# A change to a kernel

A Trainium2 kernel in raw Bass. Each change is traced through the code before it is run; then its result is given, and at the end why.

## The inputs

From the reference program:

~~~python
kernel_name = 'mk_gnn_preln_d4_gnn_r32_cd4fd2'
~~~

The reference program's inputs, by name, type and shape:

~~~text
x: float32 [3125, 64]
src: int32 [53125]
dst: int32 [53125]
edge_attr_64: float32 [53125, 64]
edge_weight: float32 [53125]
L1_gnn_W: float32 [64, 64]
L1_gnn_b: float32 [64]
L2_gnn_W_self: float32 [64, 64]
L2_gnn_W_neigh: float32 [64, 64]
L3_gnn_msg_W1: float32 [192, 128]
L3_gnn_msg_b1: float32 [128]
L3_gnn_msg_W2: float32 [128, 64]
L3_gnn_msg_b2: float32 [64]
L3_gnn_node_W1: float32 [128, 128]
L3_gnn_node_b1: float32 [128]
L3_gnn_node_W2: float32 [128, 64]
L3_gnn_node_b2: float32 [64]
L3_gnn_ln_scale: float32 [64]
L3_gnn_ln_offset: float32 [64]
~~~

## The kernel

This version passes the check below. Parts that the changes do not touch are left out, as marked.

~~~python
from contextlib import ExitStack
import concourse.bass as bass
from concourse import mybir
F32 = mybir.dt.float32
F16 = mybir.dt.float16
BF16 = mybir.dt.bfloat16
I32 = mybir.dt.int32
ALU = mybir.AluOpType
ACT = mybir.ActivationFunctionType
AX = mybir.AxisListType
N = 3125
E = 53125
D = 64
HID = 128
P = 128
NC = -(-N // P)
NPAD = NC * P
LASTN = N - (NC - 1) * P
T = -(-E // P)
FULL = E // P
TAIL = E - FULL * P
G = 4
Q = 4
IT = T // (G * Q)
ROUNDS = -(-NC // 4)
LAST_GROUP = T // G - 1
LAST_EDGES = E - LAST_GROUP * G * P
EPS = 1e-5
W = 128
assert T == G * Q * IT
WIDE = -(-N // 16) * 16
LAST_ROWS = WIDE - (NC - 1) * P
PAIRS = T // 2
PW = 20
PC = NC * PW
PS = 8
ITB = PAIRS // PS
AW = N - 1 + PW
KC = 20
SUB, KS = 32, 6
SUBS = P // SUB
KD = SUBS * KS
TK = T + KC
LOW = 2048.0
NOWHERE = 4000
NO_KEY = 512
GW = 42
RP = 3 * GW
SPAN = 4 * P
HIGH = -(-N // SPAN)
MADE = (1, 3)
SCALE = 1024.0
GROUPS = T // G
EARLY = 3 * 4 * P + 12
HALVES = (slice(0, 12), slice(12, NC))
PIECES = (slice(0, 7), slice(7, 13), slice(13, 19), slice(19, NC))
BANKS = tuple(slice(4 * k, min(4 * k + 4, NC)) for k in range(ROUNDS))
THR = SUBS * NC
FILLS = 10
IT1 = 12
NB = (T - IT1 * Q * G) // (2 * PS)
T1 = IT1 * Q * G
SC = PS * PW
SS = 16
KEYS = 3224
# ... lines 66 to 68 left out
GP = 125
PASS_DEG, PASS_L0, PASS_L1, PASS_L2, PASS_L3 = 0, 1, 4, 5, 6
NPASS = 7
def general_path(nc, sem, base_row, x, src, dst, edge_attr, edge_weight, w1, b1, w2s, w2n, mw1, mb1, mw2, mb2,
                 nw1, nb1, nw2, nb2, ln_scale, ln_offset, out):
    with ExitStack() as ctx:
        def sb(name, shape, dt=F32):
            return ctx.enter_context(nc.sbuf_tensor(name, shape, dt))
        table = nc.dram_tensor("general_table", [N, D], F32, kind="Internal").ap()
        pr_table = nc.dram_tensor("general_pr_table", [N + W, HID], F32, kind="Internal").ap()
        drel_flat = nc.dram_tensor("general_drel_flat", [T * P], F32, kind="Internal").ap()
# ... lines 80 to 130 left out
        X = sb("general_X", [P, Q, G, 2 * D])
# ... lines 132 to 140 left out
        big = ctx.enter_context(nc.psum_tensor("general_big", [P, 4, 512], F32))
        seg = ctx.enter_context(nc.psum_tensor("general_seg", [P, 4, 512], F32))
# ... lines 143 to 241 left out
            def powers(k):
                pool.wait_ge(rstd_in, k)
                pool.tensor_tensor(st_b[:, :], st_a[:, :], neg_half[0:GP, :], ALU.pow).then_inc(rstd_out, 1)
            def gathers(g):
                pool.wait_ge(table_stored, 16 * (g + 1))
                with pool.Fori(0, IT) as it:
                    for q in range(Q):
                        pool.wait_ge(idx_ready[q], g * IT + it + 1)
                        pool.wait_ge(seg_done[q], 1 + (g + 1) * IT + it)
                        pool.sem_inc(gathers_begun, 1)
                        for j in range(G):
                            pool.indirect_dma_start(
                                out=X[:, q, j, 0:D], out_offset=None, in_=table,
                                in_offset=bass.IndirectOffsetOnAxis(ap=idx[:, q, j:j + 1], axis=0)).then_inc(gathered[q], 16)
# ... lines 256 to 268 left out
        def evacuate_h(act, layer):
            for k in range(ROUNDS):
                chunks = min(4, NC - 4 * k)
                act.wait_ge(ev(f"h_ps_{layer}"), k + 1)
                nc.scalar.copy(h_t[:, 4 * k:4 * k + chunks, :],
                               seg[0:D, k % 4, 0:chunks * GP].rearrange("d (c p) -> d c p", p=GP)).then_inc(ev(f"h_t_{layer}"), 1)
# ... lines 275 to 277 left out
            def copy_idx(n, g, it, q):
                act.wait_ge(seg_done[q], 1 + n)
                nc.scalar.copy(idx[:, q, :], src_i[:, bass.ds(it * (Q * G) + q * G, G)]).then_inc(idx_ready[q], 1)
# ... lines 281 to 334 left out
            def edge_pass(n0, lhs, more=None):
                with pe.Fori(0, IT) as it:
                    for q in range(Q):
                        more(it, q)
                        pe.wait_ge(onehot_ready[q], n0 + it + 1)
                        pe.wait_ge(acc_step, n0 * (Q * G) + it * (Q * G) + (q + 1) * G)
                        for j in range(G):
                            a = lhs(q, j)
                            op = nc.tensor.matmul(seg[0:a.shape[1], q, j * W:(j + 1) * W], a, onehot[:, q, j, :],
                                                  start=True, stop=True)
                        op.then_inc(seg_done[q], 1)
            def wait_rows(g):
                def f(it, q):
                    pe.wait_ge(gathered[q], 16 * G * (g * IT + it + 1))
                return f
            def wait_ow(it, q):
                pe.wait_ge(ev(f"ow_ready{q}"), it + 1)
            def turn_acc(name):
                pe.wait_ge(acc_step, Q * G + turn_acc.passes * T)
                for c in range(NC):
                    op = nc.tensor.transpose(big_nodes[:, c, :], acc_t[:, c:N:NC], ident[0:D, 0:D])
                op.then_inc(ev(name), 1)
            def turn_h(layer):
                pe.wait_ge(ev(f"h_{layer}"), 1)
                for k in range(ROUNDS):
                    if k >= 4:
                        pe.wait_ge(ev(f"h_t_{layer}"), k - 3)
                    for c in range(4 * k, min(4 * k + 4, NC)):
                        op = nc.tensor.transpose(seg[0:D, k % 4, (c % 4) * GP:(c % 4 + 1) * GP], hs[:, c, :], ident[0:GP, 0:GP])
                    op.then_inc(ev(f"h_ps_{layer}"), 1)
# ... lines 365 to 480 left out
        def on_vector(dve):
# ... lines 482 to 484 left out
            def link(op):
                links[0] += 1
                op.then_inc(dve_chain, 1)
                dve.wait_ge(dve_chain, links[0])
            def per_node(v):
                return v[:, :].rearrange("p (c a) -> p c a", a=1).broadcast_to([GP, NC, D])
            def per_feature(v):
                return v[0:GP, :].rearrange("p (a d) -> p a d", a=1).broadcast_to([GP, NC, D])
            def invsqrt():
                pows[0] += 1
                dve.wait_ge(rstd_out, pows[0])
            def normalize(dst_, src_):
                link(dve.tensor_reduce(st_a[:, :], src_, AX.X, ALU.add))
                link(dve.tensor_scalar(st_c[:, :], st_a[:, :], 1.0 / D, None, ALU.mult))
                link(dve.tensor_tensor(dst_, src_, per_node(st_c), ALU.subtract))
                link(dve.tensor_tensor(tmp[:, :, :], dst_, dst_, ALU.mult))
                link(dve.tensor_reduce(st_c[:, :], tmp[:, :, :], AX.X, ALU.add))
                dve.tensor_scalar(st_a[:, :], st_c[:, :], 1.0 / D, EPS, ALU.mult, ALU.add).then_inc(rstd_in, 1)
                invsqrt()
                link(dve.tensor_tensor(dst_, dst_, per_node(st_b), ALU.mult))
            def pre_ln():
                normalize(hs[:, :, :], xs[:, :, :])
                link(dve.tensor_scalar(hs[:, :, :], hs[:, :, :], 0.0, None, ALU.max))
            def clear_acc():
                link(dve.memset(acc_t[:, :], 0.0))
            def edge_pass(n, weighted=False, acc=acc_t, rows=D, l3=False):
                with dve.Fori(0, IT) as it:
# ... lines 512 to 525 left out
                    for q in range(Q):
                        base = it * (Q * G) + q * G
                        bank = q % 2 if l3 else q
                        _, nodes = nc.values_load_multi_w_load_instructions(
                            base_row[0:1, bass.ds(base, G)], engines=[dve.engine], min_val=0, max_val=N - 1,
                            skip_runtime_bounds_check_because="dst holds node numbers")
                        dve.wait_ge(seg_done[q], 1 + n * IT + it + 1)
                        for j in range(G):
                            dve.wait_ge(acc_step, Q * G + n * T + base + j)
                            window = acc[:, bass.ds(nodes[j], W)]
                            dve.tensor_tensor(window, window, seg[0:rows, bank, j * W:(j + 1) * W], ALU.add).then_inc(acc_step, 1)
            dve.wait_ge(ld_edges, 9 * 16)
            dve.tensor_copy(src_t[:, :, :], raw_src[:, :, :]).then_inc(ev("src_t_ready"), 1)
# ... lines 539 to 628 left out
def dense_path(nc, sem, base_row, pair_row, x, src, dst, edge_attr, edge_weight, w1, b1, w2s, w2n, mw1, mb1, mw2, mb2,
               nw1, nb1, nw2, nb2, ln_scale, ln_offset, out):
    with ExitStack() as ctx:
        def sb(name, shape, dt=F32):
            return ctx.enter_context(nc.sbuf_tensor(name, shape, dt))
        table = nc.dram_tensor("table", [NPAD, D], F32, kind="Internal").ap()
        pr_table = nc.dram_tensor("pr_table", [NPAD, 3 * HID], BF16, kind="Internal").ap()
        table_nodes = table.rearrange("(c p) d -> p c d", p=P)
        drel_flat = nc.dram_tensor("drel_flat", [T * P], F32, kind="Internal").ap()
        A = sb("A", [P, NC, AW], F16)
        a_words = A[:, :, :].rearrange("p s d -> p (s d)").bitcast(F32)
        carved = {"prep": 0, "l3": 0}
        def carve(phase, n):
            at = carved[phase]
            carved[phase] = at + n
            assert at + n <= NC * AW // 2
            return a_words[:, at:at + n]
# ... lines 646 to 661 left out
        row_of = sb("row_of", [P, 1])
        iota_8 = sb("iota_8", [P, P, 8], F16)
        iota_r = sb("iota_r", [P, PC], F16)
        chunk_start = sb("chunk_start", [P, NC])
# ... lines 666 to 720 left out
        X = carve("l3", Q * G * 2 * D).rearrange("p (q j d) -> p q j d", q=Q, j=G)
# ... lines 722 to 756 left out
        spill = nc.dram_tensor("spilled_adjacency", [P, NC - SS, AW], F16, kind="Internal").ap()
        place = [0]
        def carve1(n):
            at = place[0]
            place[0] = at + n
            assert at + n <= (NC - SS) * AW // 2
            return spilled_words[:, at:at + n]
# ... lines 764 to 771 left out
        big = ctx.enter_context(nc.psum_tensor("big", [P, 4, 512], F32))
        seg = ctx.enter_context(nc.psum_tensor("seg", [P, 4, 512], F32))
# ... lines 774 to 780 left out
        window_built, window_kept = sem("window_built"), sem("window_kept")
# ... lines 782 to 804 left out
        def round_nodes(n, k):
            return big[:, (n * ROUNDS + k) % 4, 0:4 * D].rearrange("p (c d) -> p c d", d=D)
# ... lines 807 to 809 left out
        def pr_round(k):
            chunks = min(4, NC - 4 * k)
            return big[:, k % 4, 0:chunks * HID].rearrange("p (c h) -> p c h", h=HID)
        def per_node(v):
            return v[:, :].rearrange("p (c a) -> p c a", a=1).broadcast_to([P, NC, D])
        def load_nodes(eng, row, at, n, top):
            _, v = nc.values_load_multi_w_load_instructions(
                row[0:1, bass.ds(at, n)], engines=[eng.engine], min_val=0, max_val=top,
                skip_runtime_bounds_check_because="node or tile numbers, bounded where they were made")
            return v
        def load_rows(eng, raw, flat):
            raw = raw.rearrange("p (c e) -> p c e", e=P)
            eng.dma_start(raw[:, 0:3, :], flat[0:3 * P * P].rearrange("(c p e) -> p c e", p=P, e=P)).then_inc(ld_edges, 16)
            eng.dma_start(raw[0:FULL - 3 * P, 3, :], flat[3 * P * P:FULL * P].rearrange("(p e) -> p e", e=P)).then_inc(ld_edges, 16)
            eng.dma_start(raw[FULL - 3 * P:T - 3 * P, 3, 0:TAIL], flat[FULL * P:E].rearrange("(p e) -> p e", p=1)).then_inc(ld_edges, 16)
# ... lines 825 to 839 left out
        def early_done(eng):
            eng.wait_ge(ld_edges, 13 * 16)
            eng.wait_ge(bases_loaded, 8 * 16)
            eng.wait_ge(ld_x, 32)
            eng.wait_ge(ld_w, 16 * 4)
            eng.wait_ge(fills, FILLS)
# ... lines 846 to 922 left out
        def pad_edges(pool):
# ... lines 924 to 934 left out
            for tile, pattern, per_partition in (
                    (starts, [[SUB, THR]], 0), (iota_p[:, :], [[1, 1]], 1), (iota_8[:, :, :], [[1, P], [0, 8]], 0),
                    (iota_43[:, :], [[1, 1]], 43), (iota_r[:, :], [[1, PC]], 0), (chunk_start[:, :], [[P, NC]], 0)):
                pool.iota(tile, pattern, base=0, channel_multiplier=per_partition,
# ... lines 939 to 943 left out
            def pool_link(op):
                pool_links[0] += 1
                op.then_inc(pool_chain, 1)
                pool.wait_ge(pool_chain, pool_links[0])
# ... lines 948 to 960 left out
            def rows_summed(it, q):
                pool.wait_ge(seg_done[q], 1 + it)
            def rows_transposed(it, q):
                pool.wait_ge(transposed[q % 2], 1 + 2 * it + q // 2)
# ... lines 965 to 985 left out
            pool.sem_inc(ev("w_parts_ready"), 1)
# ... lines 987 to 989 left out
            def chunk_distance(c):
                firsts = load_nodes(pool, first_row, c * SUBS, SUBS, T)
                pool.wait_ge(hot_d_ready, c)
                for u in range(SUBS):
                    pool.tensor_tensor(rel[:, u * KS:(u + 1) * KS], dst_c[:, bass.ds(firsts[u], KS)],
                                       chunk_start[:, bass.ds(c, 1)].broadcast_to([P, KS]), ALU.subtract).then_inc(ev("rel_ready"), 1)
                pool.wait_ge(hot_d_used, c)
                for u in range(SUBS):
                    pool.tensor_copy(w_near[:, u * KS:(u + 1) * KS, :], w_parts[:, bass.ds(firsts[u], KS), :]).then_inc(ev("w_near_ready"), 1)
# ... lines 999 to 1006 left out
            def one_step(it, s, first, last):
                for lag, f in stages:
                    if first <= s - lag < last:
                        f(it + (s - lag) // Q, (s - lag) % Q)
            for s in range(peeled * Q):
                one_step(0, s, 0, GROUPS)
            with eng.Fori(peeled, IT) as it:
                for s in range(Q):
                    one_step(it, s, -longest, Q)
            for s in range(longest):
                one_step(IT, s, -longest, 0)
        def copy_idx(it, q):
            nc.scalar.copy(idx[:, q, :], src_i[:, bass.ds(it * (Q * G) + q * G, G)]).then_inc(idx_ready[q], 1)
        def on_scalar(act):
            for free in x_t_ready + hid_ready + msg_ready:
                act.sem_inc(free, 1)
            act.sem_inc(window_kept, 4)
            act.wait_ge(ld_edges, 13 * 16)
            nc.scalar.copy(dst_t, raw_dst).then_inc(ev("dst_t_ready"), 1)
            act.wait_ge(ev("src_lo_ready"), 1)
            nc.scalar.copy(key_l_t, src_lo).then_inc(ev("key_l_t_ready"), 1)
            nc.scalar.copy(src_t, raw_src).then_inc(ev("src_t_ready"), 1)
            for n, b, t in ((5, 4, drel[:, :]), (6, 6, wcol[:, :])):
                act.wait_ge(ev("cols_ps"), n)
                nc.scalar.copy(t, banks[b][:, 0:TK]).then_inc(ev("edge_cols"), 1)
            act.wait_ge(ev("w2_ps"), 1)
            nc.scalar.copy(w2_t[:, :], banks[7][:, 0:D]).then_inc(ev("edge_cols"), 1)
            act.wait_ge(ev("centred0"), 1)
            nc.scalar.activation(cur[:, :, :], total, ACT.Square).then_inc(ev("squares0"), 1)
            act.wait_ge(ev("edges_cleared"), 1)
            def keep_windows(it, degrees):
                bases = load_nodes(act, pair_row, it * PS, PS, N - 1)
                for k in range(PS):
                    act.wait_ge(window_built, it * PS + (PS + 1 + k))
                    act.wait_ge(window_kept, it * PS + (k + 4))
                    nc.scalar.copy(A[:, :, bass.ds(bases[k], PW)],
                                   big[:, k % 4, 0:PC].rearrange("p (s d) -> p s d", d=PW)).then_inc(window_kept, 1)
                    if degrees and k == PS - 2:
                        act.wait_ge(hot_d_used, it)
                        nc.scalar.copy(deg[:, bass.ds(it - 1, 1), :], seg[:, 0:1, 0:4]).then_inc(ev("deg_kept"), 1)
            keep_windows(0, False)
            with act.Fori(1, ITB) as it:
                keep_windows(it, True)
            act.wait_ge(ev("w_parts_ready"), 1)
            nc.scalar.copy(src_i[:, :], banks[5][:, 0:TK]).then_inc(ev("src_kept"), 1)
            def copy_sums(n):
                for k in range(ROUNDS):
                    cols = min(4 * P, WIDE - 4 * k * P)
                    act.wait_ge(ev("sums_ps"), n * ROUNDS + k + 1)
                    if n * ROUNDS + k >= 2:
                        act.wait_ge(ev("sums_nodes"), n * ROUNDS + k - 1)
                    nc.scalar.copy(sums_t[:, k % 2, 0:cols], seg[:, 2 + k % 2, 0:cols]).then_inc(ev("sums_t"), 1)
            for n in range(3):
                copy_sums(n)
            act.wait_ge(ev("src_kept"), 1)
            for q in range(Q):
                copy_idx(0, q)
            for k in range(ROUNDS):
                n = min(4, NC - 4 * k) * P
                act.wait_ge(ev("conv1_ps"), k + 1)
                nc.scalar.copy(acc_t[:, 4 * k * P:4 * k * P + n], seg[0:D, k % 2, 0:n]).then_inc(ev("conv1_t"), 1)
            def next_idx1(it, q):
                act.wait_ge(seg_done[q], 1 + it)
                copy_idx(it, q)
            def keep_block(b, buf, more):
                if not (isinstance(b, int) and b < 2):
                    act.wait_ge(ev("applied"), b - 1)
                for k in range(PS):
                    act.wait_ge(window_built, b * PS + (ITB * PS + PS + 1 + k))
                    nc.scalar.copy(stage1[:, buf, :, k * PW:(k + 1) * PW],
                                   big[:, k % 4, 0:PC].rearrange("p (s d) -> p s d", d=PW)).then_inc(window_kept, 1)
                    if k % 2:
                        more(b, k // 2)
            def idx_behind(b, q):
                if q:
                    if not (isinstance(b, int) and (b < 2 or b - 1 >= IT1)):
                        next_idx1(b - 1, q - 1)
                elif not (isinstance(b, int) and b < 3):
                    next_idx1(b - 2, Q - 1)
            for b in range(4):
                keep_block(b, b % 2, idx_behind)
            with act.Fori(2, NB // 2 - 1) as bb:
                for u in range(2):
                    keep_block(bb * 2 + u, u, idx_behind)
            for b in range(NB - 2, NB):
                keep_block(b, b % 2, idx_behind)
            for q in range(Q):
                act.wait_ge(seg_done[q], 1 + IT1)
                copy_idx(0, q)
            copy_sums(3)
            for k in range(ROUNDS):
                n = min(4, NC - 4 * k) * P
                act.wait_ge(ev("h_ps_L2"), k + 1)
                if k >= 2:
                    act.wait_ge(ev("turn2_used"), k - 1)
                nc.scalar.copy(turn2_ring[:, k % 2, 0:n], seg[:, k % 2, 0:n]).then_inc(ev("h_t_L2"), 1)
            for k in range(ROUNDS):
                n = min(4, NC - 4 * k) * P
                act.wait_ge(ev("h_ps_L3"), k + 1)
                nc.scalar.copy(h_t[:, 4 * k * P:4 * k * P + n], seg[D:2 * D, k % 4, 0:n]).then_inc(ev("h_t_L3"), 1)
            def pr_cols(k):
                return slice(4 * k, min(4 * k + 4, NC))
            for k in range(ROUNDS + 1):
                if k < ROUNDS:
                    act.wait_ge(ev("pr_ps"), k + 1)
                    nc.scalar.copy(pr_parts[:, pr_cols(k), 0, :], pr_round(k)).then_inc(ev("pr_high"), 1)
                if k:
                    act.wait_ge(ev("pr_copied"), k)
                    nc.scalar.copy(pr_parts[:, pr_cols(k - 1), 1, :], pr_rest[:, pr_cols(k - 1), :]).then_inc(ev("pr_middle"), 1)
            act.wait_ge(ld_l3, 15 * 16)
            def next_idx(it, q):
                if isinstance(it, int) and it == 0:
                    return
                act.wait_ge(transposed[q % 2], 1 + 2 * it + q // 2)
                copy_idx(it, q)
            def copy_rows(it, q):
                r, k = q % 2, it * 2 + q // 2
                act.wait_ge(transposed[r], k + 3)
                act.wait_ge(hid_done[r], k + 2)
                nc.scalar.copy(x_t[:, r, :], big[:, r, :]).then_inc(x_t_ready[r], 1)
            def hidden(it, q):
                r, k = q % 2, it * 2 + q // 2
                act.wait_ge(hid_done[r], k + 3)
                act.wait_ge(msg_done[r], k + 1)
                nc.scalar.activation(hid_t[:, r, :], big[:, 2 + r, :], ACT.Relu, bias=mb1_sb).then_inc(hid_ready[r], 1)
            def message(it, q):
                r, k = q % 2, it * 2 + q // 2
                act.wait_ge(msg_done[r], k + 2)
                if q >= 2:
                    act.wait_ge(seg_done[q - 2], 2 + IT1 + it)
                else:
                    act.wait_ge(seg_done[q + 2], 1 + IT1 + it)
                nc.scalar.activation(msg[:, r, :, :], seg[:, 2 + r, 0:G * D].rearrange("p (j d) -> p j d", d=D),
                                     ACT.Relu).then_inc(msg_ready[r], 1)
            steps(act, [(0, next_idx), (3, copy_rows), (4, hidden), (5, message)])
            for k in range(ROUNDS):
                n = min(4, NC - 4 * k) * P
                act.wait_ge(ev("y1_ps"), k + 1)
                if k >= 2:
                    act.wait_ge(ev("y1_used"), k - 1)
                nc.scalar.activation(y1_t[:, k % 2, 0:n], seg[:, k % 4, 0:n], ACT.Relu, bias=nb1_sb).then_inc(ev("y1_ready"), 1)
        def on_tensor(pe):
            for free in seg_done + hid_done + msg_done:
                pe.sem_inc(free, 1)
            for free in hid_done:
                pe.sem_inc(free, 1)
            pe.sem_inc(rows_made, 2)
            pe.sem_inc(window_built, PS)
            for free in transposed:
                pe.sem_inc(free, 2)
            pe.wait_ge(fills, FILLS)
            def turn_rows0(b, t, name):
                pe.wait_ge(ev(name + "_ready"), 1)
                for c in range(4):
                    op = nc.tensor.transpose(banks[b][:, c * P:(c + 1) * P], t[:, c * P:(c + 1) * P], ident[:, :])
                op.then_inc(ev("cols_ps"), 1)
            turn_rows0(0, dst_t, "dst_t")
            turn_rows0(1, key_r_t, "key_r_t")
            turn_rows0(2, key_l_t, "key_l_t")
            turn_rows0(3, key_b_t, "key_b_t")
            pe.wait_ge(ev("below_ready"), 1)
            for c in range(4):
                op = nc.tensor.matmul(banks[7][0:1, P:P + THR], ones[:, :], below[:, c * THR:(c + 1) * THR], start=(c == 0), stop=(c == 3))
            op.then_inc(ev("counts_ps"), 1)
            turn_rows0(4, drel_t, "drel_t")
            for c in range(4):
                op = nc.tensor.transpose(banks[6][:, c * P:(c + 1) * P], raw_w[:, c * P:(c + 1) * P], ident[:, :])
            op.then_inc(ev("cols_ps"), 1)
            turn_rows0(5, src_t, "src_t")
            pe.wait_ge(ld_w, 16 * 4)
            pe.wait_ge(ev("ranges_ready"), 1)
            nc.tensor.transpose(banks[7][:, 0:D], w2_cat[:, :], ident[0:D, 0:D]).then_inc(ev("w2_ps"), 1)
            pe.wait_ge(ev("edge_cols"), 3)
            pe.wait_ge(ev("keys_ready"), 1)
            def windows(it, degrees):
                for k in range(PS):
                    h = k // 4
                    if k % 4 == 0:
                        pe.wait_ge(lanes_ready, it * 2 + (h + 1))
                    pe.wait_ge(hot_r_ready, it * PS + (k + 1))
                    pe.wait_ge(window_kept, it * PS + (k + 1))
                    for j in range(2):
                        nc.tensor.matmul(big[:, k % 4, 0:PC], hot_l[:, h, :, (2 * k + j) % 8], hot_r[:, 2 * (k % 4) + j, :],
                                         start=(j == 0), stop=(j == 1))
                    last = 2 * k - 1 if k else 15
                    nc.tensor.matmul(big[:, k % 4, 0:PC].rearrange("p (s d) -> p s d", d=PW)[:, :, 0], hot_l[:, last // 8, :, last % 8],
                                     hot_b[:, h, :, k % 4], start=False, stop=True, skip_group_check=True).then_inc(window_built, 1)
                    if degrees and k == PS - 3:
                        pe.wait_ge(hot_d_ready, it)
                        pe.wait_ge(ev("w_near_ready"), it * SUBS)
                        pe.wait_ge(ev("deg_kept"), it - 1)
                        for u in range(SUBS):
                            for t in range(u * KS, (u + 1) * KS):
                                op = nc.tensor.matmul(seg[u * SUB:(u + 1) * SUB, 0, 0:4], hot_d[:, :, t], w_near[:, t, :],
                                                      start=(t == u * KS), stop=(t == (u + 1) * KS - 1))
                        op.then_inc(hot_d_used, 1)
            windows(0, False)
            with pe.Fori(1, ITB) as it:
                windows(it, True)
            pe.wait_ge(window_kept, PAIRS + 4)
            def dense_sums(n):
                parts = x_parts[n % 2 if n < 3 else 0]
                pieces = PIECES if n in (0, 3) else BANKS
                earlier = [0, len(PIECES), len(PIECES) + ROUNDS, len(PIECES) + 2 * ROUNDS][n]
                def turn_round(k):
                    pe.wait_ge(ev("sums_t"), n * ROUNDS + k + 1)
                    if n * ROUNDS + k >= 4:
                        pe.wait_ge(ev("sums_read"), n * ROUNDS + k - 3)
                    for c in range(4 * k, min(4 * k + 4, NC)):
                        wide = min(P, WIDE - c * P)
                        op = nc.tensor.matmul(round_nodes(n, k)[0:wide, c % 4, :], sums_t[:, k % 2, (c % 4) * P:(c % 4) * P + wide], join[:, :],
                                              start=True, stop=True)
                    op.then_inc(ev("sums_nodes"), 1)
                for k in range(ROUNDS):
                    cols = min(4 * P, WIDE - 4 * k * P)
                    if n * ROUNDS + k >= 2:
                        pe.wait_ge(ev("sums_t"), n * ROUNDS + k - 1)
                    for s in range(NC):
                        if k == 0:
                            for i, piece in enumerate(pieces):
                                if s == piece.start:
                                    pe.wait_ge(ev("parts_ready"), earlier + i + 1)
                        if n == 3 and s == SS:
                            pe.wait_ge(ev(f"reloaded{k}"), 16)
                        op = nc.tensor.matmul(seg[:, 2 + k % 2, 0:cols], parts[:, s, :, :], A[:, s, 4 * k * P:4 * k * P + cols],
                                              start=(s == 0), stop=(s == NC - 1))
                    op.then_inc(ev("sums_ps"), 1)
                    if k:
                        turn_round(k - 1)
                turn_round(ROUNDS - 1)
            for n in range(3):
                dense_sums(n)
            pe.wait_ge(ev("conv1_in"), 1)
            pe.wait_ge(ev("src_kept"), 1)
            for k in range(ROUNDS):
                if k >= 2:
                    pe.wait_ge(ev("conv1_t"), k - 1)
                for c in range(4 * k, min(4 * k + 4, NC)):
                    op = nc.tensor.transpose(seg[0:D, k % 2, (c % 4) * P:(c % 4 + 1) * P], cur[:, c, :], ident[:, :])
                op.then_inc(ev("conv1_ps"), 1)
            pe.wait_ge(ev("conv1_t"), ROUNDS)
            def weigh_pairs(b, q):
                it = b + ITB
                for k in (2 * q, 2 * q + 1):
                    h = k // 4
                    if k % 4 == 0:
                        pe.wait_ge(lanes_ready, it * 2 + (h + 1))
                    pe.wait_ge(hot_r_ready, it * PS + (k + 1))
                    pe.wait_ge(window_kept, it * PS + (k + 1))
                    for j in range(2):
                        for m in range(2):
                            op = nc.tensor.matmul(big[:, k % 4, 0:PC], hot_l1[:, h, m, :, (2 * k + j) % 8], hot_r1[:, 2 * (k % 4) + j, :],
                                                  start=(j == 0 and m == 0), stop=(j == 1 and m == 1))
                    op.then_inc(window_built, 1)
            def apply_block(b, buf, q):
                if q == 0:
                    pe.wait_ge(window_kept, (b + ITB) * PS + (PS + 4))
                    if not (isinstance(b, int) and b == 0):
                        pe.wait_ge(acc_step, b * 12 - 11)
                for s in range(PIECES[q].start, PIECES[q].stop):
                    op = nc.tensor.matmul(seg[0:D, 2 + buf, 0:SC], cur[:, s, :], stage1[:, buf, s, :],
                                          start=(s == 0), stop=(s == NC - 1))
                if q == Q - 1:
                    op.then_inc(ev("applied"), 1)
            def group_sums(it, q):
                pe.wait_ge(gathered[q], (it + 1) * (16 * G))
                pe.wait_ge(onehot_ready[q], it + 1)
                pe.wait_ge(acc_step, it * 12 + (1 + (2, 3, 8, 13)[q]))
                for j in range(G):
                    op = nc.tensor.matmul(seg[0:D, q % 2, 0:GW], rows1[:, q, j, :], onehot1[:, q, j, :],
                                          start=(j == 0), stop=(j == G - 1))
                op.then_inc(seg_done[q], 1)
            for q in range(Q):
                weigh_pairs(0, q)
            for q in range(Q):
                weigh_pairs(1, q)
                apply_block(0, 0, q)
            with pe.Fori(1, NB // 2) as bb:
                for u in range(2):
                    for q in range(Q):
                        weigh_pairs(bb * 2 + u, q)
                        apply_block(bb * 2 + (u - 1), (u + 1) % 2, q)
                        group_sums(bb * 2 + (u - 2), q)
            for q in range(Q):
                apply_block(NB - 1, (NB - 1) % 2, q)
            pe.wait_ge(acc_step, Q + SUMS1)
            for c in range(NC):
                op = nc.tensor.matmul(big_nodes[:, c, :], acc_t[:, c * P:(c + 1) * P], w1_sb[:, :], start=True, stop=True)
                if c % 8 == 7 or c == NC - 1:
                    op.then_inc(ev("conv1_out"), 1)
            dense_sums(3)
            pe.wait_ge(ev("nb_ready"), 1)
            for k in range(ROUNDS + 1):
                if k < ROUNDS:
                    if k >= 2:
                        pe.wait_ge(ev("h_t_L2"), k - 1)
                    for c in range(4 * k, min(4 * k + 4, NC)):
                        op = nc.tensor.transpose(seg[:, k % 2, (c % 4) * P:(c % 4 + 1) * P], h_nb[:, c, :], ident[:, :])
                    op.then_inc(ev("h_ps_L2"), 1)
                if k >= 1:
                    pe.wait_ge(ev("h_t_L2"), k)
                    for c in range(4 * k - 4, min(4 * k, NC)):
                        op = nc.tensor.matmul(big_nodes[:, c, :], turn2_ring[:, (k - 1) % 2, (c % 4) * P:(c % 4 + 1) * P], w2_t[:, :],
                                              start=True, stop=True)
                    op.then_inc(ev("turn2_used"), 1)
            pe.wait_ge(ev("h_L3"), 1)
            for k in range(ROUNDS):
                if k >= 4:
                    pe.wait_ge(ev("h_t_L3"), k - 3)
                for c in range(4 * k, min(4 * k + 4, NC)):
                    op = nc.tensor.transpose(seg[:, k % 4, (c % 4) * P:(c % 4 + 1) * P], h_nb[:, c, :], ident[:, :])
                op.then_inc(ev("h_ps_L3"), 1)
            pe.wait_ge(ev("mw1_r_loaded"), 16)
            for k in range(ROUNDS):
                pe.wait_ge(ev("h_t_L3"), k + 1)
                if k >= 4:
                    pe.wait_ge(ev("pr_copied"), k - 3)
                for c in range(4 * k, min(4 * k + 4, NC)):
                    op = nc.tensor.matmul(big[:, k % 4, (c % 4) * HID:(c % 4 + 1) * HID], h_t[:, c * P:(c + 1) * P], mw1_r, start=True, stop=True)
                op.then_inc(ev("pr_ps"), 1)
            pe.wait_ge(ev("pr_copied"), ROUNDS)
            pe.wait_ge(ld_l3, 15 * 16)
            pe.wait_ge(ev("mb2_ready"), 1)
            def make_rows(it, q):
                if q not in MADE:
                    return
                u = q // 2
                pe.wait_ge(senders_ready, it * 2 + (u + 3))
                pe.wait_ge(rows_chosen, it * 2 + (u + 1))
                nc.tensor.matmul(made, hot_high[:, u, :], others, start=True, stop=False)
                for m in (1, 2, 3, 0):
                    held = h_parts[:, :, m::4, :]
                    for k in range(2):
                        op = nc.tensor.matmul(made[:, 0:held.shape[2] * D], hot_low[:, u, m, :], held[:, k, :, :],
                                              start=False, stop=(m == 0 and k == 1))
                op.then_inc(rows_made, 1)
            def turn_rows(it, q):
                r, k = q % 2, it * 2 + q // 2
                if q in MADE:
                    pe.wait_ge(gathered[q], it * (16 * G - 16) + (16 * G * IT1 + 16 * G - 16))
                    pe.wait_ge(rows_chosen, it * 2 + (q // 2 + 2))
                else:
                    pe.wait_ge(gathered[q], (it + (IT1 + 1)) * (16 * G))
                pe.wait_ge(edges_loaded[q], (it + 1) * 16)
                pe.wait_ge(x_t_ready[r], k + 1)
                for j in range(G):
                    op = nc.tensor.transpose(big[:, r, j * P:(j + 1) * P], X[:, q, j, :], ident[:, :])
                op.then_inc(transposed[r], 1)
            def hidden_sums(it, q):
                r, k = q % 2, it * 2 + q // 2
                pe.wait_ge(x_t_ready[r], k + 2)
                pe.wait_ge(hid_ready[r], k + 1)
                pe.wait_ge(onehot_t_ready[q], it + 1)
                pe.wait_ge(prw_loaded[q], (it + 1) * 16)
                nc.tensor.matmul(big[:, 2 + r, :], mw1_se, x_t[:, r, :], start=True, stop=False)
                nc.tensor.matmul(big[:, 2 + r, :], prw[:, q, :], onehot_t[:, q, :], start=False, stop=True).then_inc(hid_done[r], 1)
            def message_sums(it, q):
                r, k = q % 2, it * 2 + q // 2
                pe.wait_ge(hid_ready[r], k + 2)
                pe.wait_ge(msg_ready[r], k + 1)
                nc.tensor.matmul(seg[:, 2 + r, 0:G * D], ones_bf[:, :], mb2_sum, start=True, stop=True)
                for j in range(G):
                    op = nc.tensor.matmul(seg[:, 2 + r, j * D:(j + 1) * D], hid_t[:, r, j * P:(j + 1) * P],
                                          mw2_sb, start=False, stop=True, skip_group_check=True)
                op.then_inc(msg_done[r], 1)
            def window_sums(it, q):
                r, k = q % 2, it * 2 + q // 2
                pe.wait_ge(msg_ready[r], k + 2)
                pe.wait_ge(onehot_ready[q], it + (IT1 + 1))
                pe.wait_ge(acc_step, it * Q + (Q + SUMS1 + q - 1))
                for j in range(G):
                    op = nc.tensor.matmul(seg[r * D:(r + 1) * D, 0, 0:GW], msg[:, r, j, :], onehot3[:, q, j, :],
                                          start=(j == 0), stop=(j == G - 1))
                op.then_inc(seg_done[q], 1)
            pe.wait_ge(ev("h_parts_ready"), 1)
            steps(pe, [(0, make_rows), (1, turn_rows), (2, hidden_sums), (3, message_sums), (4, window_sums)])
            pe.wait_ge(acc_step, Q + SUMS1 + GROUPS)
            for k in range(ROUNDS + 1):
                if k < ROUNDS:
                    n = min(4, NC - 4 * k) * P
                    cols = slice(4 * k * P, 4 * k * P + n)
                    if k >= 4:
                        pe.wait_ge(ev("y1_ready"), k - 3)
                    nc.tensor.matmul(seg[:, k % 4, 0:n], nw1_ah, acc_mem[:, cols], start=True, stop=True).then_inc(ev("y1_ps"), 1)
                if k >= 1:
                    pe.wait_ge(ev("y1_ready"), k)
                    for c in range(4 * k - 4, min(4 * k, NC)):
                        op = nc.tensor.matmul(big_nodes[:, c, :], y1_t[:, (k - 1) % 2, (c % 4) * P:(c % 4 + 1) * P], nw2_sb,
                                              start=True, stop=True)
                    op.then_inc(ev("y1_used"), 1)
        def on_vector(dve):
            dve.sem_inc(acc_step, Q)
            dve.sem_inc(senders_ready, 2)
            dve.sem_inc(rows_chosen, 1)
            links = [0]
            def link(op):
                links[0] += 1
                op.then_inc(dve_chain, 1)
                dve.wait_ge(dve_chain, links[0])
            def per_feature(v):
                return v.rearrange("p (a d) -> p a d", a=1).broadcast_to([P, NC, D])
            def invsqrt(root=st_b[:, :], square=st_a[:, :], step=st_d[:, :]):
                guess = root.bitcast(I32)
                link(dve.tensor_scalar(guess, square.bitcast(I32), 1, None, ALU.logical_shift_right))
                link(dve.tensor_scalar(guess, guess, -1.0, float(0x5f3759df), ALU.mult, ALU.add))
                for _ in range(3):
                    link(dve.tensor_tensor(step, root, root, ALU.mult))
                    link(dve.scalar_tensor_tensor(step, step, -0.5, square, ALU.mult, ALU.mult))
                    link(dve.scalar_tensor_tensor(root, step, 1.5, root, ALU.add, ALU.mult))
            bank_cols = [slice(8 * m, min(8 * m + 8, NC)) for m in range(4)]
            def centre(dst_, src_, tmp, cols):
                link(dve.tensor_reduce(st_a[:, cols], src_[:, cols, :], AX.X, ALU.add))
                link(dve.tensor_scalar(st_c[:, cols], st_a[:, cols], 1.0 / D, None, ALU.mult))
                link(dve.tensor_tensor(dst_[:, cols, :], src_[:, cols, :], per_node(st_c)[:, cols, :], ALU.subtract))
                link(dve.tensor_tensor(tmp[:, cols, :], dst_[:, cols, :], dst_[:, cols, :], ALU.mult))
                link(dve.tensor_reduce(st_c[:, cols], tmp[:, cols, :], AX.X, ALU.add))
                link(dve.tensor_scalar(st_a[:, cols], st_c[:, cols], 1.0 / D, EPS, ALU.mult, ALU.add))
            def split3(value, parts, rest):
                link(dve.tensor_copy(parts(0), value))
                link(dve.tensor_tensor(rest, value, parts(0), ALU.subtract))
                link(dve.tensor_copy(parts(1), rest))
                link(dve.tensor_tensor(rest, rest, parts(1), ALU.subtract))
                link(dve.tensor_copy(parts(2), rest))
            def one_hots(n, onehot, weighted, it, q):
                dve.wait_ge(seg_done[q], it + (1 + n * IT1))
                for j in range(G):
                    t = it * (Q * G) + (q * G + j)
                    if weighted:
                        op = dve.tensor_scalar(onehot[:, q, j, :], iota_r[:, 0:GW], drel[:, bass.ds(t, 1)], wcol[:, bass.ds(t, 1)],
                                               ALU.is_equal, ALU.mult)
                    else:
                        op = dve.tensor_scalar(onehot[:, q, j, :], iota_r[:, 0:GW], drel[:, bass.ds(t, 1)], None, ALU.is_equal)
                op.then_inc(onehot_ready[q], 1)
            def add_window(n, sums, it, q, steps_done):
                node = load_nodes(dve, base_row, it * (Q * G) + q * G, 1, N - 1)[0]
                dve.wait_ge(seg_done[q], it + (2 + n * IT1))
                dve.wait_ge(acc_step, steps_done)
                window = acc_t[:, bass.ds(node, GW)]
                dve.tensor_tensor(window, window, sums, ALU.add).then_inc(acc_step, 1)
            def weighted_lanes(b, h):
                it = b + ITB
                tiles = bass.ds(b * (2 * PS) + (T1 + 8 * h), 8)
                dve.wait_ge(window_built, it * PS + (5 + 4 * h))
                same_as(lanes1, key_l[:, tiles], P, 8).then_inc(ev("lanes_plain"), 1)
                dve.wait_ge(ev("lanes_plain"), b * 2 + (h + 1))
                for m, part in enumerate((mantissa_hi, mantissa_lo)):
                    op = dve.tensor_tensor(hot_l1[:, h, m, :, :], lanes1,
                                           part[:, tiles].rearrange("p (a k) -> p a k", a=1).broadcast_to([P, P, 8]), ALU.mult)
                op.then_inc(lanes_ready, 1)
            def weighted_hots(b, q):
                it = b + ITB
                for k in (2 * q, 2 * q + 1):
                    dve.wait_ge(window_built, it * PS + (k + 5))
                    for j in range(2):
                        t = b * (2 * PS) + (T1 + 2 * k + j)
                        op = dve.tensor_scalar(hot_r1[:, 2 * (k % 4) + j, :], iota_r[:, :], key_r[:, bass.ds(t, 1)],
                                               scale1[:, bass.ds(t, 1)], ALU.is_equal, ALU.mult)
                    op.then_inc(hot_r_ready, 1)
            def add_pairs(b, buf, half, steps_done):
                nodes = load_nodes(dve, pair_row, b * PS + (T1 // 2 + 4 * half), 4, N - 1)
                dve.wait_ge(ev("applied"), b + 1)
                for i in range(4):
                    k = 4 * half + i
                    dve.wait_ge(acc_step, steps_done + i)
                    window = acc_t[:, bass.ds(nodes[i], PW)]
                    dve.tensor_tensor(window, window, seg[0:D, 2 + buf, k * PW:(k + 1) * PW], ALU.add).then_inc(acc_step, 1)
            def block_step(b, buf, hots, rows, sums, added):
                for q in range(Q):
                    if hots and q % 2 == 0:
                        weighted_lanes(b, q // 2)
                    if hots:
                        weighted_hots(b, q)
                    if rows:
                        one_hots(0, onehot1, True, b - 2, q)
                    at = b * 12 - 23 + (0, 1, 2, 7)[q]
                    if sums(q):
                        group = (b - 2, q - 3) if q == 3 else (b - 3, q + 1)
                        add_window(0, seg[0:D, group[1] % 2, 0:GW], group[0], group[1], at)
                    if added and q >= 2:
                        add_pairs(b - 2, buf, q - 2, at + (1 if hots or q == 2 else 0))
            def senders(it, q):
                if q % 2:
                    return
                u = q // 2
                dve.wait_ge(keys_loaded[u], (it + 1) * 16)
                dve.tensor_scalar(keys_low[:, u, :], keys[:, u, :], SPAN - 1, None, ALU.bitwise_and).then_inc(ev("keys_split"), 1)
                dve.tensor_scalar(keys_high[0:HIGH, u, :], keys[0:HIGH, u, :], 9, None, ALU.logical_shift_right).then_inc(ev("keys_split"), 1)
                dve.wait_ge(ev("keys_split"), it * 4 + (2 * u + 2))
                dve.wait_ge(rows_made, it * 2 + (u + 1))
                for m in range(4):
                    dve.tensor_scalar(hot_low[:, u, m, :], keys_low[:, u, :], iota_4[:, m:m + 1], 1.0 / SCALE, ALU.is_equal, ALU.mult)
                dve.tensor_scalar(hot_high[:, u, :], keys_high[0:HIGH, u, :], iota_p[0:HIGH, 0:1], None, ALU.is_equal).then_inc(senders_ready, 1)
            def choose_rows(it, q):
                if q not in MADE:
                    return
                u = q // 2
                dve.wait_ge(rows_made, it * 2 + (u + 3))
                dve.wait_ge(transposed[q % 2], 1 + 2 * it + q // 2)
                dve.tensor_reduce(X[:, q, 2, 0:D], made.rearrange("p (s f) -> p f s", f=D), AX.X, ALU.max).then_inc(rows_chosen, 1)
            def receivers(it, q):
                dve.wait_ge(hid_done[q % 2], 1 + 2 * it + q // 2)
                dve.wait_ge(drel_loaded[q], (it + 1) * 16)
                dve.tensor_scalar(onehot_t[:, q, :], drel_bc[:, q, :], row_of[0:RP, 0:1], None, ALU.is_equal).then_inc(onehot_t_ready[q], 1)
            dve.wait_ge(ld_edges, 13 * 16)
            dve.wait_ge(bases_loaded, 8 * 16)
            dve.wait_ge(fills, FILLS)
            def rows_of(v):
                return v.rearrange("p (c e) -> p c e", e=P)
            def per_tile(v):
                return v.rearrange("p (c a) -> p c a", a=1).broadcast_to([P, 4, P])
# ... lines 1517 to 1540 left out
            def same_as(out_, keys, lanes, wide):
                return dve.tensor_tensor(out_, keys.rearrange("p (a k) -> p a k", a=1).broadcast_to([P, lanes, wide]),
                                         iota_8[:, 0:lanes, 0:wide], ALU.is_equal)
            def window_hots(it, degrees):
                for h in range(2):
# ... lines 1546 to 1568 left out
            def split_features(buf, value, rest, cols):
                parts = x_parts[buf]
                link(dve.tensor_copy(parts[:, cols, 0, :], value))
                link(dve.tensor_tensor(rest, value, parts[:, cols, 0, :], ALU.subtract))
                link(dve.tensor_scalar(parts[:, cols, 1, :], rest, LOW, None, ALU.mult))
# ... lines 1574 to 1720 left out
SHARED = {"ow_ready0": "pr_high", "ow_ready1": "pr_middle", "ow_ready2": "keys_loaded0", "ow_ready3": "keys_loaded1",
          "rstd_in": "senders_ready", "rstd_out": "rows_made", "self_out": "rows_chosen", "self_kept": "keys_split",
          "neigh_out": "h_parts_ready"}
def build(nc, *args):
    dst = args[2]
    with ExitStack() as ctx:
        sems = {}
        def sem(name):
            if name not in sems:
                sems[name] = ctx.enter_context(nc.semaphore(name))
            return sems[name]
        base_row = ctx.enter_context(nc.sbuf_tensor("base_row", [1, T + G], I32))
        pair_row = ctx.enter_context(nc.sbuf_tensor("pair_row", [1, PAIRS], I32))
        crowded = ctx.enter_context(nc.sbuf_tensor("crowded", [1, 1], I32))
        base_loaded, base_steps, crowded_ready = sem("base_loaded"), sem("base_steps"), sem("crowded_ready")
        with nc.sbuf_tensor("early_loads", [P, EARLY], F32), \
                nc.sbuf_tensor("tile_block", [1, T], I32) as tile_block, nc.sbuf_tensor("same", [1, 4, T], F32) as same:
# ... lines 1738 to 1741 left out
        def is_crowded(eng):
            eng.wait_ge(crowded_ready, 1)
            _, v = nc.values_load_multi_w_load_instructions(
                crowded[0:1, 0:1], engines=[eng.engine], min_val=0, max_val=1,
                skip_runtime_bounds_check_because="a comparison's result")
            return v[0] != 0
        @block.sync
        def _(sp):
            sp.dma_start(base_row[:, 0:FULL], dst[0:FULL * P].rearrange("(a t e) -> a t e", a=1, e=P)[:, :, 0],
                         allow_slow_non_contiguous=True).then_inc(base_loaded, 16)
            sp.dma_start(base_row[:, FULL:T], dst[FULL * P:FULL * P + 1].rearrange("(a t) -> a t", a=1)).then_inc(base_loaded, 16)
            dense["load_edges"](sp)
            with sp.If(is_crowded(sp)):
                dense["early_done"](sp)
                general["sync"](sp)
            with sp.Else():
                dense["sync"](sp)
        @block.gpsimd
        def _(pool):
            dense["pad_edges"](pool)
            with pool.If(is_crowded(pool)):
                dense["early_done"](pool)
                general["gpsimd"](pool)
            with pool.Else():
                dense["gpsimd"](pool)
        @block.scalar
        def _(act):
            dense["load_bases"](act)
            with act.If(is_crowded(act)):
                dense["early_done"](act)
                general["scalar"](act)
            with act.Else():
                dense["scalar"](act)
        @block.tensor
        def _(pe):
            with pe.If(is_crowded(pe)):
                dense["early_done"](pe)
                general["tensor"](pe)
            with pe.Else():
                dense["tensor"](pe)
# ... lines 1782 to 1804 left out
_INS = ['x', 'src', 'dst', 'edge_attr_64', 'edge_weight', 'L1_gnn_W', 'L1_gnn_b', 'L2_gnn_W_self', 'L2_gnn_W_neigh',
        'L3_gnn_msg_W1', 'L3_gnn_msg_b1', 'L3_gnn_msg_W2', 'L3_gnn_msg_b2', 'L3_gnn_node_W1', 'L3_gnn_node_b1',
        'L3_gnn_node_W2', 'L3_gnn_node_b2', 'L3_gnn_ln_scale', 'L3_gnn_ln_offset']
_OUTS = [((N, D), 'float32')]
def kernel(**inputs):
# ... lines 1810 to 1815 left out
    for name in _INS:
        a = _np.ascontiguousarray(inputs[name])
        arrays[f"in_{name}_dram"] = a
        args.append(nc.dram_tensor(f"in_{name}_dram", a.shape, _mybir.dt.from_np(a.dtype), kind="ExternalInput").ap())
    for i, (shape, dtype) in enumerate(_OUTS):
        dt = _mybir.dt.from_np(_np.dtype(dtype))
        args.append(nc.dram_tensor(f"out_{i}_dram", shape, dt, kind="ExternalOutput").ap())
# ... lines 1823 to 1827 left out
~~~

## The check

Each version is built for the chip and then run in the instruction-level simulator with its race detector on. The run must end, and the outputs must be finite and agree with the reference within bounds. A version can fail by a data race, a semaphore race, a deadlock, NaN or inf, wrong values, a read of memory that it has not written, or a refusal by the build. The simulator fills memory that was never written with NaN and refuses most reads of bytes that still belong to an earlier tile.

## Change 1, to the kernel above

~~~diff
--- before.py
+++ after.py
@@ -1204,6 +1204,10 @@
             with pe.Fori(1, ITB) as it:
                 windows(it, True)
             pe.wait_ge(window_kept, PAIRS + 4)
+            def keep_warm(bank, products):
+                for _ in range(products):
+                    nc.tensor.matmul(bank, iota_8[:, 0:P // 8, :], iota_8[:, 0:4 * P // 8, :], start=True, stop=True)
+            keep_warm(seg[:, 3, :], 26)
             def dense_sums(n):
                 parts = x_parts[n % 2 if n < 3 else 0]
                 pieces = PIECES if n in (0, 3) else BANKS
@@ -1236,6 +1240,7 @@
                 turn_round(ROUNDS - 1)
             for n in range(3):
                 dense_sums(n)
+            keep_warm(seg[:, 3, :], 46)
             pe.wait_ge(ev("conv1_in"), 1)
             pe.wait_ge(ev("src_kept"), 1)
             for k in range(ROUNDS):
@@ -1289,11 +1294,13 @@
                         group_sums(bb * 2 + (u - 2), q)
             for q in range(Q):
                 apply_block(NB - 1, (NB - 1) % 2, q)
+            keep_warm(big[:, 3, :], 8)
             pe.wait_ge(acc_step, Q + SUMS1)
             for c in range(NC):
                 op = nc.tensor.matmul(big_nodes[:, c, :], acc_t[:, c * P:(c + 1) * P], w1_sb[:, :], start=True, stop=True)
                 if c % 8 == 7 or c == NC - 1:
                     op.then_inc(ev("conv1_out"), 1)
+            keep_warm(seg[:, 1, :], 60)
             dense_sums(3)
             pe.wait_ge(ev("nb_ready"), 1)
             for k in range(ROUNDS + 1):
@@ -1309,6 +1316,7 @@
                         op = nc.tensor.matmul(big_nodes[:, c, :], turn2_ring[:, (k - 1) % 2, (c % 4) * P:(c % 4 + 1) * P], w2_t[:, :],
                                               start=True, stop=True)
                     op.then_inc(ev("turn2_used"), 1)
+            keep_warm(seg[:, 2, :], 48)
             pe.wait_ge(ev("h_L3"), 1)
             for k in range(ROUNDS):
                 if k >= 4:
~~~

### Trace

1. The hunks, in order.
 - Hunk 1 defines `keep_warm(bank, products)`: matmuls over `iota_8`, `start=True, stop=True`, no increment. It is called on `seg` bank 3, 26 times, after `pe.wait_ge(window_kept, PAIRS + 4)`.
 - Hunk 2: `seg` bank 3, 46 times, after `dense_sums(2)`.
 - Hunk 3: `big` bank 3, 8 times, after the last `apply_block`; then `seg` bank 1, 60 times, before `dense_sums(3)`.
 - Hunk 4: `seg` bank 2, 48 times, after the L2 loop.

2. Are the operands legal? `iota_8` is `[P, P, 8]` F16. `iota_8[:, 0:16, :]` gives 128 stationary columns and `iota_8[:, 0:64, :]` gives 512 moving ones. The output is 512 fp32 on 128 partitions, exactly the 2 KiB bank that the Trainium skill's PSUM page allows one matmul. Three-dimensional operands already stand in `parts[:, s, :, :]` and `held[:, k, :, :]`. Values are at most 127, so each sum is finite.

3. Who writes `iota_8` before the first read? `pad_edges` fills it with `pool.iota`. PE waits `fills` at FILLS; the line that increments it is left out. Independently, `same_as` on the vector engine reads `iota_8` to make lanes, and `windows` waits on `lanes_ready`, so the iota precedes PE's use. `iota_8` is its own `sb` tensor; no printed line overwrites it. Some carved buffers and `on_vector` lines are left out, so a later reuse cannot be read here.

4. Call 1, `seg` bank 3. Arithmetic: T = 416, PAIRS = 208, ITB = 26. `window_kept` starts at 4 and gains 26·8 = 208, so 212 is reached only after the last window copy. Could an early user still read this bank? If `banks[7]` is this bank, it held the counts and the w2 transpose. The w2 copy is ACT's third `edge_cols` increment, and PE waited `edge_cols` 3. Previously `parts_ready` stood before the first bank-3 product; does the counts read need it? `chunk_distance` loads `first_row`, and its `w_near_ready` is awaited in `windows`; PE also waits `ranges_ready` before the w2 transpose writes that bank. The exact line making `first_row` is left out, but PE's own earlier transpose already needs that read finished. ACT's pending `src_i` copy reads `banks[5]`, another bank.

5. Does call 1 spoil a sum? `dense_sums(0)` next writes bank 3 at k = 1 with `start=(s == 0)`, which overwrites. TensorE matmuls complete in program order.

6. Call 2, `seg` bank 3. ROUNDS = 7; rounds 1, 3, 5 use bank 3 and round 6 uses bank 2. `turn_round(6)` for n = 2 waits `sums_t` at 2·7 + 7 = 21, after ACT's copies of rounds 5 and 6. The conv1 transposes use banks 0 and 1. The next bank-3 use is `apply_block(1, 1, q)`, starting with `start=(s == 0)`. No live data is lost.

7. Call 3, `big` bank 3. NB = 14. Might ACT still be copying window k = 7 of block 13? `apply_block(13, 1, 0)` waits `window_kept` at (13 + 26)·8 + 12 = 324; the total is 4 + 208 + 112 = 324. Every copy is finished. Chunk 24 of `big_nodes` is written afterwards with start.

8. Call 4, `seg` bank 1. `group_sums` for q = 1 and 3 wrote it, and `add_window` reads it on the vector engine. Could the last add still run? `pe.wait_ge(acc_step, Q + SUMS1)` precedes the conv1 products. Adds come to 14·8 + 12·4 = 160 on top of 4; SUMS1's definition is not printed. Block counting agrees: 12 steps per block, `at` at b = 3 being 13. Conv1 reads all of `acc_t`, so its wait must cover every add. `copy_sums(3)` reads banks 2 and 3. Next, transposes rewrite bank 1 before `h_ps_L2`.

9. Call 5, `seg` bank 2. Its last reader is ACT's round-6 copy, and `turn_round(6)` for n = 3 waits `sums_t` 28. The L2 ring uses banks 0 and 1. The L3 transposes rewrite bank 2 at k = 2, before its third `h_ps_L3`.

10. Semaphores and accumulation: no increment or wait is added, and `op` is untouched by `keep_warm`, so counts and deadlock freedom stand. No group is open in a target bank at any call.

11. Weighing: no fault found. The riskiest access is call 4 on `seg` bank 1 against the vector adds, closed by `pe.wait_ge(acc_step, Q + SUMS1)`. What remains is unseen: vector reads of `seg` and reuse of `iota_8`. The forecast is a pass.

Verdict before the run: it passes the check (chance of passing: 88 in 100).

### Result

The version passed the check. It also gave the right result on a Trainium2 chip.

## Why change 1 passed

A near version failed with a data race:

~~~text
PsumBankConflict: PSUM bank conflict (core 0): PE WRITE(seg) and the earlier Activation READ(seg) both use PSUM bank 5, partitions 0-31, and nothing orders them: the earlier instruction is Activation instruction #253 and engine PE is only synchronized with Activation instructions through #252.
Prior Instruction I-2139 : ACT TensorCopy wait:S[w_parts_ready]>=1 out=[dt.int32@src_i_set:[[436, 128], [1, 436]]] in=[dt.float32@seg_set+512:[[2048, 128], [1, 436]]]  update:S[src_kept]++1
[cut]
~~~

From that version to this one:

~~~diff
--- before.py
+++ after.py
@@ -1208,5 +1208,5 @@
                 for _ in range(products):
                     nc.tensor.matmul(bank, iota_8[:, 0:P // 8, :], iota_8[:, 0:4 * P // 8, :], start=True, stop=True)
-            keep_warm(seg[:, 1, :], 26)
+            keep_warm(seg[:, 3, :], 26)
             def dense_sums(n):
                 parts = x_parts[n % 2 if n < 3 else 0]
@@ -1241,5 +1241,5 @@
             for n in range(3):
                 dense_sums(n)
-            keep_warm(seg[:, 1, :], 46)
+            keep_warm(seg[:, 3, :], 46)
             pe.wait_ge(ev("conv1_in"), 1)
             pe.wait_ge(ev("src_kept"), 1)
~~~

The first filler runs at its earliest point: `pe.wait_ge(window_kept, PAIRS + 4)` needs 212, which the last window copy supplies (4 + 26·8). Directly behind that copy, ACT still has `nc.scalar.copy(src_i[:, :], banks[5][:, 0:TK])` to run. PE is ordered behind it only later: first by the `sums_t` wait in `turn_round(0)` of `dense_sums(0)`, since ACT raises `sums_t` after that copy, and by name at `pe.wait_ge(ev("src_kept"), 1)`.

The change holds because `keep_warm(seg[:, 3, :], 26)` writes a different bank. The near version wrote `seg[:, 1, :]` there. Its message names the read by instruction I-2139: `seg_set+512`, the second 512-word bank of `seg`, called PSUM bank 5, with `update:S[src_kept]++1`. PE was ordered only through Activation #252, likely the last window copy, and the read is #253. The PE instruction is not printed; it is likely the 26-product filler.

The rule is in the message and in the Trainium skill's PSUM page: two engines must be ordered on one bank and quadrant, whatever the addresses or values.

For bank 3, the earlier w2 copy is behind `pe.wait_ge(ev("edge_cols"), 3)`. The filler's products are then overwritten by `start=(s == 0)` in round 1 of `dense_sums(0)`.

The trace in hindsight. The forecast was right. Step 4 decided it: it noted that the `src_i` copy was still pending and that `banks[5]` is another bank. It gave this one sentence, yet that is exactly the conflict of the near version.

Steps 3, 4 and 8 rested partly on left-out lines: the `fills` increment, the reader of the counts behind `first_row`, and the value of SUMS1. The result settles for this program that no unseen vector read of `seg` and no reuse of `iota_8` broke the simulated run. The message's `seg_set+512` confirms that `seg` bank 1 is PSUM bank 5, and so supports the reading of `banks[7]` as `seg` bank 3.

To carry over. When filler matmuls are put ahead of an existing wait, check which PSUM bank each other engine may still be reading at that point, since a result nobody uses still occupies its bank.
